# A change to a kernel

A Trainium2 kernel in raw Bass. Each change is traced through the code before it is run; then its result is given, and at the end why.

## The inputs

The reference program's inputs, by name, type and shape:

~~~text
L0_attn_x: float32 [4, 1024, 128]
L0_attn_W_in: float32 [128, 512]
L0_attn_conv_w: float32 [256, 4]
L0_attn_conv_b: float32 [256]
L0_attn_W_xproj: float32 [256, 40]
L0_attn_W_dt: float32 [8, 256]
L0_attn_b_dt: float32 [256]
L0_attn_A_log: float32 [256, 16]
L0_attn_D: float32 [256]
L0_attn_W_out: float32 [256, 128]
L0_ffn_wg: float32 [128, 8]
L0_ffn_w1: float32 [8, 128, 512]
L0_ffn_b1: float32 [8, 512]
L0_ffn_w2: float32 [8, 512, 128]
L0_ffn_b2: float32 [8, 128]
L1_attn_Wq: float32 [128, 128]
L1_attn_Wk: float32 [128, 128]
L1_attn_Wv: float32 [128, 128]
L1_attn_Wo: float32 [128, 128]
L1_attn_Wf1: float32 [128, 8]
L1_attn_Wf2: float32 [8, 128]
L1_attn_Wg1: float32 [128, 8]
L1_attn_Wg2: float32 [8, 128]
L1_attn_norm_weight: float32 [128]
L1_ffn_phi_w: float32 [2048, 128]
L1_ffn_phi_b: float32 [2048]
L1_ffn_expert_w: float32 [64, 128, 128]
L1_ffn_expert_b: float32 [64, 128]
~~~

## The kernel

This version passes the check below. Parts that the changes do not touch are left out, as marked.

~~~python
from contextlib import ExitStack
import numpy as np
import concourse.bass as bass
from concourse import mybir
F32 = mybir.dt.float32
BF16 = mybir.dt.bfloat16
U32 = mybir.dt.uint32
ALU = mybir.AluOpType
ACT = mybir.ActivationFunctionType
AX = mybir.AxisListType.X
P = 128
CHUNK = 512
EPS = 1e-5
LOWEST = -3.0e38
BATCH, TIME, D = 4, 1024, 128
TOKENS = BATCH * TIME
TILES = TOKENS // P
PER_BATCH = TIME // P
HALVES = TIME // CHUNK
# ... lines 20 to 28 left out
DI, DS, DCONV, RANK = 256, 16, 4, 8
DT = DI // P
CONV_PAD = DCONV - 1
LOW = 96 + RANK + 1
HEADS, HD = 16, 8
NEXP, PSLOT = 64, 32
SOFT = NEXP * PSLOT
ST = SOFT // P
EPT = P // PSLOT
NH = NEXP // 2
UNITS = 2 * TILES
RING = 4
HW = SOFT // 2
NA = 5
GROUP = 4
PUT = 8
ENGINES = 5
# ... lines 46 to 53 stand in the diff
NB = 4
ROUTES = ((0, 1), (1, 3), (3, 5), (5, 7), (7, 8))
R = len(ROUTES) + 1
CHOOSE, LOCATE = {2: 0, 4: 1, 6: 2}, {3: 0, 5: 1, 7: 2}
NKV = 8
ODD = 2
LEAD = 3
FIRST = 3
LAG = 3
SLOT_BANKS = (1, 2, 3, 0)
LAST_TOKENS = ((TILES - 4, TILES - 2), (TILES - 2, TILES - 1), (TILES - 1, TILES))
BY_DVE, BY_POOL = (2, 6), (0, 1, 3, 4, 5, 7)
def build(nc, a, out, disp, ytok, bvals, vrows, lrows):
    with ExitStack() as ctx:
        def sb(name, shape, dt=F32):
            return ctx.enter_context(nc.sbuf_tensor(name, shape, dt))
        sems = {}
        def sem(name):
            if name not in sems:
                sems[name] = ctx.enter_context(nc.semaphore(name))
            return sems[name]
# ... lines 75 to 85 left out
        def resident(name, shape, src, dt=F32):
            t = sb("c_" + name, shape, dt)
            full = t[tuple(slice(None) for _ in shape)]
            loads[name not in ("ident", "rev", "wg", "row_id")].append((full, src))
            return t
        ident = resident("ident", [P, P], a["k_ident"])
# ... lines 92 to 99 left out
        W_x = resident("W_x", [P, DT, RANK + 2 * DS], a["L0_attn_W_xproj"].rearrange("(k p) n -> p k n", p=P))
        W_dt = resident("W_dt", [P, DI], a["h_W_dt"])
        A_log = resident("A_log", [P, DT, DS], a["L0_attn_A_log"].rearrange("(k p) n -> p k n", p=P))
# ... lines 103 to 124 left out
        A_neg = sb("A_neg", [P, DT, DS])
        stats = sb("stats", [P, TILES, 6])
        ln_s = sb("ln_s", [P, 9, TILES])
        stage = sb("stage", [P, HALVES, CHUNK])
        ARENA = 120 * 256
        arena = sb("arena", [P, ARENA])
# ... lines 131 to 148 left out
        cut = Cut()
        cut.at = ARENA - 6 * P
# ... lines 151 to 155 left out
        cut = Cut()
# ... lines 157 to 159 left out
        dT = stage
# ... lines 161 to 169 left out
        rank = cut([K, TILES])
        put_at = cut([K * TILES], U32)
        empty = cut([YR, PER_CHUNK])
        carry = cut([E])
        y_at = cut([YR * PER_CHUNK], U32)
        blank = yg[:, :, :, :].rearrange("p a b d -> p (a b d)")[:, 0:8 * ROW]
        diag_g = cut([K * TILES, P])
        assert cut.at <= setup_at, (cut.at, setup_at)
        cut = Cut()
        dts = cut([BATCH, TIME])
        sp_relu = cut([SP, DT * CHUNK])
        uc = cut([DT, BATCH, TIME])
        zs = cut([DT, BATCH, TIME])
        delta = XN[:, :, :].rearrange("p a b -> p (a b)")[:, 0:BATCH * TIME]
        delta2 = cut([BATCH * TIME])
# ... lines 185 to 191 stand in the diff
        bcm = delta[:, 2304:2560].bitcast(BF16)
        cut.at = 0
        dtu = XT[:, 0:2, CONV_PAD:]
# ... lines 195 to 200 stand in the diff
        cut = Cut()
        cut.at += ODD
        q_s = cut([2, TIME])
        k_s = cut([2, TIME])
        cut.at += 8 - ODD
        vb = [cut([TIME]) for _ in range(NB - 1)]
        cut.at = NEXP * D + ST * D
        kv = [cut([TIME]) for _ in range(2)]
        kv += [XN[:, 8 * b:8 * (b + 1), :].rearrange("p a b -> p (a b)")[:, 0:TIME] for b in (2, 3)]
        cut.at += 2 * CHUNK
        rms = cut([2, CHUNK])
        nrm = cut([2, CHUNK])
        g_s = cut([2, TIME])
        late = [cut([TIME]) for _ in range(3)]
        head_sum = cut([HD, P])
# ... lines 216 to 222 left out
        sq = stage
        IN_COMBINE = 5
        cut = Cut()
# ... lines 226 to 238 left out
        cut.at = NEXP * D
        Yt = cut([ST, D])
        Lt = [cut([SOFT])]
        cut.at = eb_at
# ... lines 243 to 257 left out
        def pbank(i, n=1):
            return ps[:, i, :] if n == 1 else ps[:, i:i + n, :].rearrange("p a b -> p (a b)")
        LAST_BANKS = [[pbank(i) for i in (6, 0, 1, 7)], [pbank(i) for i in (2, 3, 4, 5)]]
        def normed(n, t):
            return XN[:, t, 0:D] if n == 3 else stage[:, t // PER_CHUNK % 2, D * (t % PER_CHUNK):D * (t % PER_CHUNK + 1)]
# ... lines 263 to 276 left out
        def weighed(g):
# ... lines 278 to 284 left out
        def loaded_rows(s, t):
            return 16 * (1 + SCANS // NB + (TILES + HD * BATCH) // NB * s + t // NB + 1)
# ... lines 287 to 299 left out
        def stage_end(eng, k):
            eng.drain().then_inc(sem("stage"), 1)
            eng.wait_ge(sem("stage"), ENGINES * (k - 1))
        def hold(eng, s, value):
            eng.wait_ge(s, value)
            if not isinstance(value, int):
                eng.nop(nofuse=True)
# ... lines 307 to 319 left out
        def nth(g, states):
            return g // DS * len(states) + states.index(g % DS)
        def unit(g):
            return g // (DT * DS), g // DS % DT, g % DS
        block = ctx.enter_context(nc.Block())
        @block.sync
        def _(sp_):
            def tokens_in(b):
                sp_.dma_start(X[:, PER_BATCH * b:PER_BATCH * (b + 1), :],
# ... lines 329 to 347 left out
            def experts(m, k):
# ... lines 349 to 362 left out
                def rows(chunk, c, turned):
                    if not below(turned, 1):
                        sp_.wait_ge(sem("d_T"), turned)
                        sp_.wait_ge(sem("y_at"), turned)
# ... lines 367 to 391 left out
            sp_.wait_ge(sem("gated"), CHUNKS)
# ... lines 393 to 399 left out
            for g in range(SCANS):
# ... lines 401 to 404 left out
                if n in POOL_STATES:
                    i = nth(g, POOL_STATES)
# ... lines 407 to 410 left out
                    sp_.dma_start(Cs[:, i % 2, :], bvals[DS + n, TIME * b:TIME * (b + 1)].partition_broadcast(P)).then_inc(sem(f"Cs{i % 2}"), 16)
            sp_.wait_ge(sem("scan_sum"), SCANS)
# ... lines 413 to 417 left out
            def soft(s):
                ebs = a["L1_ffn_expert_b"].rearrange("(s j) h -> j s h", j=EPT)
                def expert_weights(i):
# ... lines 421 to 423 left out
                    elif i < ST + EPT:
                        j = i - ST
                        sp_.dma_start(eb[PSLOT * j:PSLOT * (j + 1), :, :], ebs[j].partition_broadcast(PSLOT)).then_inc(sem("we"), 16)
                def load_rows(t):
# ... lines 428 to 430 left out
                    if t >= len(Lt):
                        sp_.wait_ge(sem("turned"), TURNED_STATES + 2 * (TILES * s + t - len(Lt) + 1))
                    elif q in (1, 2):
                        sp_.wait_ge(sem("xns"), TILES * s + TILES // 2 * q)
                    elif q == 3:
# ... lines 436 to 441 left out
                for u in range(UNITS):
# ... lines 443 to 447 left out
                    if u == UNITS // 2 + PER_BATCH:
# ... lines 449 to 453 left out
            for b in range(BATCH):
# ... lines 455 to 461 left out
                for v in range(HD):
                    n = HD * b + v
                    if n >= NB:
                        sp_.wait_ge(sem("scan_in"), SCANS + n + 1 - NB)
# ... lines 466 to 483 left out
        def _(pool):
# ... lines 485 to 517 left out
                store(E // 2 - 1, False, True)
                if m == 1:
                    stage_end(pool, k + 1)
            experts(0, 0)
            pool.wait_ge(sem("l2"), done(0, 4 * E // 2 - 1, PER_CHUNK - 1))
            pool.memset(dts[:, :, :], 0.0).then_inc(sem("ones"), 1)
            def step_size(v):
                b, h = v // 2, v % 2
                pool.wait_ge(sem("sp3"), v + 1)
                for d in range(DT):
                    part = slice(CHUNK * d, CHUNK * (d + 1))
                    pool.tensor_tensor(dlt[d][:, b * TIME + CHUNK * h:b * TIME + CHUNK * (h + 1)], sp_relu[:, v % SP, part],
                                       sp_ln[:, v % SP, part], ALU.add).then_inc(sem("delta"), 1)
            def input_term(g):
                b, d, n = unit(g)
# ... lines 533 to 542 stand in the diff
                i = nth(g, POOL_STATES)
                hold(pool, sem(f"Cs{i % 2}"), 16 * (i // 2 + 1))
                pool.tensor_tensor(w[g % NW], w[g % NW], Cs[:, i % 2, :], ALU.mult).then_inc(sem("term_pool"), 1)
            for v in range(CHUNKS - 1):
                step_size(v)
            input_term(0)
            input_term(1)
            step_size(CHUNKS - 1)
            pool.wait_ge(sem("delta"), DT * CHUNKS)
            for g in range(0, SCANS, 2):
                if g and (g - 1) % DS in POOL_STATES:
                    output_term(g - 1)
# ... lines 555 to 561 stand in the diff
                base = UNITS * s
                def normalise(u, r):
                    hold(pool, sem("rD"), u + 1)
                    if not below(u, RING):
                        hold(pool, sem("slotX"), u + 1 - RING)
                    pool.tensor_tensor(Dd[:, r, :].rearrange("p (n q) -> p n q", q=PSLOT),
                                       Ed[:, r, :].rearrange("p (n q) -> p n q", q=PSLOT),
                                       over(rD[:, r, :], PSLOT), ALU.mult).then_inc(sem("Dd"), 1)
                def shift(u, r):
                    hold(pool, sem("mD"), u + 1)
                    if not below(u, RING):
                        hold(pool, sem("Dd"), u + 1 - RING)
                    pool.tensor_tensor(Ed[:, r, PSLOT * NA:].rearrange("p (n q) -> p n q", q=PSLOT),
                                       Lc[:, r, PSLOT * NA:].rearrange("p (n q) -> p n q", q=PSLOT),
                                       over(mD[:, r, NA:], PSLOT), ALU.add).then_inc(sem("Es"), 1)
# ... lines 577 to 594 left out
            def product(n):
                b, v = n // HD, n % HD
                pool.wait_ge(sem(f"row_in{n % NB}"), 16 * (SCANS // NB + 2 + (TILES + n) // NB))
# ... lines 598 to 601 left out
                if n >= NKV:
                    pool.wait_ge(sem("scan_sum"), SCANS + n + 1 - NKV)
                pool.tensor_tensor(kv[n % NKV], k_s[:, b % 2, :], vb[n % NB], ALU.mult).then_inc(sem("scan_in"), 1)
            def query_term(n):
                if n % HD == 0:
                    pool.wait_ge(sem("kq"), 4 * (n // HD + 1))
                pool.wait_ge(sem("scan"), SCANS + n + 1)
# ... lines 609 to 632 left out
        def _(act):
# ... lines 634 to 651 left out
            def ln_copies(n, b, h, bank):
                c = 2 * b + h
                if n in KEPT:
                    hold(act, sem("ln_x"), 8 * n + c + 1)
                    act.activation(XN[:, ds(4 * c, 4), 0:D], stage[:, h, :].rearrange("p (j d) -> p j d", d=D),
                                   ACT.Copy).then_inc(sem("ln_keep"), 1)
                hold(act, sem("ln_T"), 8 * n + c + 1)
                rows = P - 1 if n == 3 else P
                act.activation(XT[0:rows, ds(b, 1), CONV_PAD + CHUNK * h:CONV_PAD + CHUNK * (h + 1)].rearrange("p a t -> p (a t)"),
                               pbank(bank)[0:rows, :], ACT.Copy).then_inc(sem("ln_XT"), 1)
# ... lines 662 to 667 left out
            def copy_u(v, b, h, first):
                for d in range(DT):
# ... lines 670 to 672 left out
                    act.activation(u_pad[:, d, CONV_PAD + CHUNK * h:CONV_PAD + CHUNK * (h + 1)], pbank(d), ACT.Copy)\
                        .then_inc(sem("u_sb"), 1)
            def first_taps(v, h):
                for d in range(DT):
# ... lines 677 to 679 left out
                    act.activation(cacc[:, d, :], tap(d, h, 0), ACT.Copy, scale=conv_w[:, d, 0:1]).then_inc(sem(f"tap{d}"), 1)
            def experts(m, k):
                hold(act, sem("gates"), 2 * m + 1)
                act.activation(g1[5], g1[4], ACT.Exp).then_inc(sem("g_exp"), 1)
                if m == 1:
                    for c in range(4):
                        act.wait_ge(sem("phi_ps"), c + 1)
                        act.activation(phiT[0:P - 1, CHUNK * c:CHUNK * (c + 1)], pbank(c)[0:P - 1, :], ACT.Copy)\
                            .then_inc(sem("prepared"), 1)
                if m == 0:
                    act.wait_ge(sem("consts1"), 16 * len(loads[1]))
                    chain(act.activation(A_neg[:, :, :], A_log[:, :, :], ACT.Exp))
                    chain(act.activation(A_neg[:, :, :], A_neg[:, :, :], ACT.Copy, scale=-1.0))
                hold(act, sem("gates"), 2 * m + 2)
                for q in range(K):
                    for t in range(TILES):
                        ins = act.activation(diag_g[:, K * t + q, :], ident[:, :], ACT.Copy, scale=gate[:, q, t:t + 1])
                ins.then_inc(sem("diag_g"), 1)
                def evac_T(v, c):
                    hold(act, sem("d_T"), v + 1)
                    act.activation(dT[:, c, :], pbank(c), ACT.Copy).then_inc(sem("dT"), 1)
# ... lines 701 to 750 left out
            def low_rank(v, b, h):
                hold(act, sem("bc_ps"), v + 1)
                act.activation(BCs[0:96, ds(b * TIME + CHUNK * h, CHUNK)], pbank(6 + h)[0:96, :], ACT.Copy).then_inc(sem("dts"), 1)
                if below(v, 1):
                    act.wait_ge(sem("ones"), 8)
                act.activation(dts[0:LOW, ds(b, 1), CHUNK * h:CHUNK * (h + 1)].rearrange("p a t -> p (a t)"),
                               pbank(6 + h)[0:LOW, :], ACT.Copy).then_inc(sem("dts"), 1)
# ... lines 758 to 764 left out
                act.activation(sp_ln[:, v % SP, :], sp_ln[:, v % SP, :], ACT.Ln, bias=1.0).then_inc(sem("sp3"), 1)
            def decay(g):
                b, d, n = unit(g)
                if g >= 2:
                    hold(act, sem("scan"), g - 1)
                if g % (DT * DS) == 0:
                    act.wait_ge(sem("delta"), DT * 2 * (b + 1))
                act.activation(pbank(4 - 2 * (g % 2), 2), dlt[d][:, TIME * b:TIME * (b + 1)], ACT.Exp, scale=A_neg[:, d, n:n + 1])\
                    .then_inc(sem("dA"), 1)
            def output_gates():
                act.wait_ge(sem("bc"), 1)
                act.activation(W_in[:, :], pbank(0), ACT.Copy).then_inc(sem("BCs"), 1)
            def skip(q):
                b, d = q // DT, q % DT
                if q:
                    act.wait_ge(sem("yz"), q)
# ... lines 781 to 797 stand in the diff
                softplus(v)
            decay(0)
            softplus(CHUNKS - 1)
            decay(1)
            output_gates()
# ... lines 803 to 817 stand in the diff
                    ln_copies(2, (c - 1) // 2, (c - 1) % 2, 6 if c > 1 else 0)
            ln_copies(2, BATCH - 1, 1, 6)
            stage_end(act, 2)
            experts(1, 2)
            def soft(s, k, beside=None, ahead=None):
                base = UNITS * s
                def copy_xt(t, r):
                    if not below(t, 2):
                        hold(act, sem("L"), base + 2 * t - 2)
                    act.activation(xts[:, r, :], XT[:, ds(t // PER_BATCH, 1), ds(CONV_PAD + (P * t) % TIME, P)]
                                   .rearrange("p a t -> p (a t)"), ACT.Copy).then_inc(sem("xts"), 1)
                def copy_xn(t, r):
                    if not below(t, 2):
                        hold(act, sem("slotX"), base + 2 * t - 2)
                    act.activation(xns[:, r, :], XN[:, ds(t, 1), 0:D].rearrange("p a d -> p (a d)"),
                                   ACT.Copy).then_inc(sem("xns"), 1)
                def copy_L(u, r):
# ... lines 835 to 839 left out
                    act.activation(Lc[:, r, :], pbank(2 * (r % 2), 2), ACT.Copy).then_inc(sem("Lc"), 1)
# ... lines 841 to 884 left out
                def exp_T(t, p):
                    v = first + t
                    act.wait_ge(sem("turned"), TURNED_STATES + 2 * v + p + 1)
# ... lines 888 to 893 left out
                def inverse_sum(t):
# ... lines 895 to 898 left out
                    if t >= len(Rz):
                        act.wait_ge(sem("weighed"), TURNED_STATES + v + 1 - len(Rz))
                    act.activation(Rz[t % len(Rz)], lnz, ACT.Exp, scale=-1.0).then_inc(sem("Rz"), 1)
                def copy_maxima(c):
# ... lines 903 to 905 left out
                    act.activation(mS, maxima_bank(c), ACT.Copy, scale=-1.0).then_inc(sem("mS"), 1)
                def fill(t, p):
# ... lines 908 to 913 left out
                    act.activation(pbank(2 * p, 2).rearrange("p (a b) -> p a b", b=P),
                                   mS[:, at:at + P].unsqueeze(1).to_broadcast([P, ST // 2, P]), ACT.Copy)\
# ... lines 916 to 933 left out
                for t in range(FIRST, TILES):
# ... lines 935 to 940 left out
                    elif t < TILES - 1:
# ... lines 942 to 957 left out
                act.activation(Wo[:, :], Wo[:, :], ACT.Copy, scale=norm_w[:, 0:1]).then_inc(sem("Wo_w"), 1)
# ... lines 959 to 969 left out
            def value_rows(x):
                if x >= 2:
                    act.preload_act_table(ACT.Sigmoid)
                for h in range(HALVES):
# ... lines 974 to 976 left out
                    act.activation(v_s[:, x % 2, CHUNK * h:CHUNK * (h + 1)], gla_bank(x, "v", h), ACT.Copy).then_inc(sem("v_s"), 1)
            def low_rows(x):
                for h in range(HALVES):
                    act.wait_ge(sem("low_ps"), 2 * x + h + 1)
                    act.activation(low[:, h, :], gla_bank(x, "low", h), ACT.Copy).then_inc(sem("low"), 1)
# ... lines 982 to 1002 left out
            def forget_bank(b):
                act.wait_ge(sem("fg"), 4 * b + 2)
                if b:
                    act.wait_ge(sem("scan"), SCANS + HD * b)
                else:
                    act.wait_ge(sem("kq"), 2)
                act.activation(pbank(0, 2), f_s, ACT.Copy).then_inc(sem("f_bank"), 1)
            def query_bank(b):
                act.wait_ge(sem("kq"), 4 * (b + 1))
                if b:
                    act.wait_ge(sem("term_dve"), DVE_TERMS + len(BY_DVE) * b)
                act.activation(pbank(2, 2), q_s[:, b % 2, :], ACT.Copy).then_inc(sem("q_bank"), 1)
# ... lines 1015 to 1030 left out
            def negated_means(at):
                chain(act.activation(ln_s[:, 6, at:at + 4], ln_s[:, 7, at:at + 4], ACT.Copy, scale=-1.0))
                for t in range(at, at + PER_CHUNK):
                    ins = act.activation(ln_s[:, 0, t:t + 1], ln_s[:, 4, t:t + 1], ACT.Copy, scale=ln_s[:, 6, t:t + 1])
# ... lines 1035 to 1043 left out
            def ln_turned(c):
                act.wait_ge(sem("ln_T"), 8 * 5 + c + 1)
                act.activation(XT[0:P - 1, c // 2, CONV_PAD + CHUNK * (c % 2):CONV_PAD + CHUNK * (c % 2 + 1)],
                               pbank(6 + c % 2)[0:P - 1, :], ACT.Copy)\
# ... lines 1048 to 1098 left out
            act.wait_ge(sem("scan_in"), SCANS + HD * BATCH)
            soft(1, 5, last_batch, third_batch)
        @block.vector
        def _(dve):
# ... lines 1103 to 1119 left out
            def ln_apply(n, c, h, tiles=PER_CHUNK):
# ... lines 1121 to 1127 left out
                for j in range(tiles):
                    row = normed(n, 4 * c + j) if n == 3 else stage[:, h, D * j:D * (j + 1)]
# ... lines 1130 to 1136 left out
            def choose(m, r, q=0):
# ... lines 1138 to 1151 left out
                if q == 0:
                    chain(dve.scalar_tensor_tensor(g8[2][:, ts, :], mq, LOWEST, src, ALU.mult, ALU.add))
            def locate(m, r, q=0):
# ... lines 1155 to 1161 left out
                chain(dve.tensor_tensor_scan(incl[:, 0:n * E], segments(n), pbank(5)[:, TILES * E:TILES * E + n * E], 0.0,
                                             ALU.mult, ALU.add))
                chain(dve.tensor_tensor(here, incl[:, 0:n * E].rearrange("p (e t) -> p t e", t=n),
                                        pbank(5)[:, 0:n * E].rearrange("p (t e) -> p t e", e=E), ALU.add))
                if r:
                    chain(dve.tensor_tensor(here, here, carry.unsqueeze(1).to_broadcast([P, n, E]), ALU.add))
                    chain(dve.tensor_tensor(carry, carry, by_e[:, :, n - 1], ALU.add))
# ... lines 1169 to 1171 left out
                dve.tensor_scalar(base[:, q, ts], rank[:, q, ts], -float(CAP), float(SLOTS - 1), ALU.mult, ALU.add)
                chain(dve.tensor_reduce(place[:, q, ts], here, AX, ALU.add))
                dve.tensor_scalar(far[:, q, ts], place[:, q, ts], CAP + 0.5, FAR, ALU.is_gt, ALU.mult)
                chain(dve.tensor_tensor(slot[:, q, ts], place[:, q, ts], base[:, q, ts], ALU.add))
                dve.tensor_tensor(put_at[:, TILES * q + PER_CHUNK * c0:TILES * q + PER_CHUNK * c1], slot[:, q, ts], far[:, q, ts],
                                  ALU.add).then_inc(sem("slots"), 1)
# ... lines 1178 to 1185 left out
            for c in range(CHUNKS):
# ... lines 1187 to 1189 left out
                if c == 1:
                    dve.wait_ge(sem("consts0"), 16 * len(loads[0]))
                    chain(dve.tensor_scalar(tri[:, :], tri_f, -1.0, None, ALU.add))
# ... lines 1193 to 1212 left out
            def experts(m, k):
# ... lines 1214 to 1218 left out
                chain(dve.tensor_scalar(den, e2, 1.0, None, ALU.add))
# ... lines 1220 to 1226 left out
                for g in range(TILES // PUT):
                    dve.wait_ge(sem(f"put{g}"), 16 * PUT * (K * m + 1))
                    ids = XN[:, PUT * g:PUT * (g + 1), D]
                    dve.tensor_scalar(ids, ids, 1.0, None, ALU.add).then_inc(sem("second"), 1)
                sbase = 16 * m
                def places(v, r, loaded, used):
# ... lines 1233 to 1238 left out
                    dve.scalar_tensor_tensor(y_at[:, PER_CHUNK * r:PER_CHUNK * (r + 1)], rows, -1.0, empty[:, r, :], ALU.add, ALU.add)\
                        .then_inc(sem("y_at"), 1)
                def add_bias(n, r, e):
                    dve.wait_ge(sem("l2"), done(m, n))
                    dve.tensor_tensor(yo[:, r, :, :], pbank(6 + r % 2).rearrange("p (j d) -> p j d", d=D),
                                      b2[:, ds(e, 1), :].to_broadcast([P, PER_CHUNK, D]), ALU.add).then_inc(sem("y_out"), 1)
                def add_bias_by_tile(n, r):
                    for j in range(PER_CHUNK):
                        dve.wait_ge(sem("l2"), done(m, n, j))
                        dve.tensor_tensor(yo[:, r, j, :], LAST_BANKS[n % 2][j][:, 0:D], b2[:, E - 1, :], ALU.add)\
                            .then_inc(sem("y_out"), 1)
                def chunks(i, first, last=False):
                    for r in range(YR):
                        p, c = r // 2, r % 2
                        v = sbase + 4 * i + r
                        for hb in (1, 3):
                            dve.wait_ge(sem("l1"), HB * v + hb + 1)
                            dve.tensor_scalar(hT[:, c, hb, :], pbank(2 + hb),
                                              b1[:, ds(2 * i + p, 1), hb:hb + 1].rearrange("p a b -> p (a b)"), 0.0,
                                              ALU.add, ALU.max).then_inc(sem("hT_dve"), 1)
                        if last and r == YR - 1:
                            add_bias_by_tile(4 * i + r - 1, r - 1)
                        elif not (first and r == 0):
# ... lines 1262 to 1273 left out
                for grp in range(TILES // GROUP):
                    dve.wait_ge(sem("y_sum"), 8 * m + grp + 1)
                    xb = X[:, GROUP * grp:GROUP * (grp + 1), :]
                    dve.tensor_tensor(xb, xb, weighed(grp).rearrange("p (j d) -> p j d", d=D), ALU.add)\
                        .then_inc(sem("gated"), 1)
                    dve.wait_ge(sem("gated"), 8 * m + grp + 1)
# ... lines 1280 to 1299 left out
            def project(b, first):
                for h in range(HALVES):
                    v = 2 * b + h
                    for j in range(1, DCONV):
                        for d in range(DT):
                            dve.wait_ge(sem(f"tap{d}"), 3 * v + j)
                            dve.scalar_tensor_tensor(cacc[:, d, :], tap(d, h, j), conv_w[:, d, j:j + 1], cacc[:, d, :],
                                                     ALU.mult, ALU.add).then_inc(sem(f"conv{d}" if j == DCONV - 1 else f"tap{d}"), 1)
# ... lines 1308 to 1310 left out
            def magnitude(v):
# ... lines 1312 to 1317 left out
                dve.scalar_tensor_tensor(sp_ln[:, v % SP, :], sp_relu[:, v % SP, :], -2.0, x, ALU.mult, ALU.add).then_inc(sem("sp1"), 1)
# ... lines 1319 to 1328 left out
            def spread_steps_times_u(q):
                b, d = q // DT, q % DT
                dve.wait_ge(sem("scan_in"), DS * (q - 1))
                dve.wait_ge(sem("scan_fill"), 2 * q - 1)
                dve.tensor_tensor(dtu[:, q % 2, :], pbank(0, 2), uc[:, d, b, :], ALU.mult).then_inc(sem("dtu"), 1)
            def scan(g):
                dve.wait_ge(sem("dA"), g + 1)
                dve.wait_ge(sem("scan_in"), g + 1)
                dve.tensor_tensor_scan(w[g % NW], pbank(4 - 2 * (g % 2), 2), w[g % NW], 0.0, ALU.mult, ALU.add)\
                    .then_inc(sem("scan"), 1)
            def output_term(g):
                dve.wait_ge(sem("scan"), g + 1)
                dve.wait_ge(sem("bc"), nth(g, DVE_STATES) + 2)
                dve.tensor_tensor(w[g % NW], w[g % NW], pbank(0, 2), ALU.mult).then_inc(sem("term_dve"), 1)
            def gated(q):
                b, d = q // DT, q % DT
                dve.wait_ge(sem("scan_sum"), DS * (q + 1))
                dve.tensor_tensor(uc[:, d, b, :], pbank(6, 2), zs[:, d, b, :], ALU.mult).then_inc(sem("yz"), 1)
            dve.wait_ge(sem("zs"), DT * CHUNKS)
            steps_times_u(0)
            steps_times_u(1)
# ... lines 1350 to 1362 stand in the diff
                xb = X[:, 4 * c:4 * (c + 1), :]
                chain(dve.tensor_tensor(xb, xb, projected(c).rearrange("p (j d) -> p j d", d=D), ALU.add))
                dve.nop().then_inc(sem("m_add"), 1)
                ln_statistics(2, c)
            add_and_measure(0)
            ln_apply(2, 0, 0)
            add_and_measure(1)
            gated(GROUPS - 1)
            number_rows()
            for c in range(2, CHUNKS):
                add_and_measure(c)
                if c in LOCATE:
                    locate(1, LOCATE[c])
                ln_apply(2, c - 1, (c - 1) % 2)
                if c in CHOOSE:
# ... lines 1378 to 1382 left out
            def soft(s, k, beside=None):
# ... lines 1384 to 1393 left out
                def sums(u, r):
                    dve.wait_ge(sem("Ed"), u + 1)
                    dve.tensor_reduce(sD[:, r, NA:], Ed[:, r, PSLOT * NA:].rearrange("p (n q) -> p n q", q=PSLOT), AX, ALU.add)\
# ... lines 1397 to 1423 left out
                def tree(t):
# ... lines 1425 to 1429 left out
                    chain(dve.tensor_tensor(sums8, E[:, 0:8, :], E[:, 8:16, :], ALU.add))
                    chain(dve.tensor_tensor(sums8[:, 0:4, :], sums8[:, 0:4, :], sums8[:, 4:8, :], ALU.add))
                    chain(dve.tensor_tensor(sums8[:, 0:2, :], sums8[:, 0:2, :], sums8[:, 2:4, :], ALU.add))
                    if t >= 2:
                        dve.wait_ge(sem("total"), v - 1)
                    dve.tensor_tensor(part[t % 2], sums8[:, 0, :], sums8[:, 1, :], ALU.add).then_inc(sem("tree"), 1)
                def weigh(t):
                    dve.wait_ge(sem("Rz"), first + t + 1)
                    dve.tensor_tensor(Ec[t % RING], Ec[t % RING], Rz[t % len(Rz)].unsqueeze(1).to_broadcast([P, ST, P]), ALU.mult)\
                        .then_inc(sem("weighed"), 1)
                def residual(t0, t1):
# ... lines 1441 to 1443 left out
                    dve.scalar_tensor_tensor(xb, token_bank(s, t0)[:, P * at:P * (at + t1 - t0)].rearrange("p (j d) -> p j d", d=D), 0.5,
                                             xb, ALU.mult, ALU.add).then_inc(sem("s_add"), 1)
# ... lines 1446 to 1466 left out
                for g in SLOT_BANKS:
# ... lines 1468 to 1472 left out
                    dve.tensor_tensor(Yt[:, 4 * g:4 * (g + 1), :], pbank(4 + g).rearrange("p (s h) -> p s h", h=D),
                                      eb[:, 4 * g:4 * (g + 1), :], ALU.add).then_inc(sem("Yt"), 1)
# ... lines 1475 to 1504 left out
            def scan(n):
# ... lines 1506 to 1508 left out
                dve.wait_ge(sem("scan_in"), SCANS + n + 1)
                dve.tensor_tensor_scan(kv[n % NKV], pbank(0, 2), kv[n % NKV], 0.0, ALU.mult, ALU.add)\
                    .then_inc(sem("scan"), 1)
            def query_term(n):
                dve.wait_ge(sem("scan"), SCANS + n + 1)
                dve.wait_ge(sem("q_bank"), n // HD + 1)
                dve.tensor_tensor(kv[n % NKV], kv[n % NKV], pbank(2, 2), ALU.mult).then_inc(sem("term_dve"), 1)
            def gated(y):
                dve.wait_ge(sem("scan_sum"), SCANS + HD * (y + 1))
                dve.tensor_tensor(og[:, y % 2, :], g_s[:, y % 2, :], pbank(4, 2), ALU.mult).then_inc(sem("og"), 1)
            def attended(c):
                dve.wait_ge(sem("a_out"), c + 1)
                xb = X[:, 4 * c:4 * (c + 1), :]
                dve.tensor_tensor(xb, xb, pbank(6 + c % 2).rearrange("p (j d) -> p j d", d=D), ALU.add).then_inc(sem("a_add"), 1)
# ... lines 1523 to 1534 left out
            for b in range(1, BATCH):
# ... lines 1536 to 1539 left out
                if b == BATCH - 1:
                    gated(b - 1)
# ... lines 1542 to 1544 left out
                if b < BATCH - 1:
                    gated(b - 1)
# ... lines 1547 to 1563 left out
            gated(3)
# ... lines 1565 to 1577 left out
        def _(pe):
            pe.wait_ge(sem("ones"), 7)
            pe.wait_ge(sem("consts0"), 16 * len(loads[0]))
            def warm(n):
                for _ in range(n):
                    pe.matmul(pbank(7)[:, 0:P], ident[:, :], ident[:, :], start=True, stop=True)
            def ln_turn(n, c, h, bank):
# ... lines 1585 to 1590 left out
                for j in range(PER_CHUNK):
                    row = normed(n, 4 * c + j) if n == 3 else stage[:, h, P * j:P * (j + 1)]
                    ins = pe.transpose(pbank(bank)[:, P * j:P * (j + 1)], row, ident[:, :])
                ins.then_inc(sem("ln_T"), 1)
            def gates(m, c):
# ... lines 1596 to 1599 left out
                for t in range(PER_CHUNK * c, PER_CHUNK * (c + 1)):
                    b, j = t // PER_BATCH, t % PER_BATCH
# ... lines 1602 to 1635 left out
            def experts(m, k):
                base = 16 * m
                def turn(v, c, loaded):
# ... lines 1639 to 1641 left out
                    for j in range(PER_CHUNK):
                        ins = pe.transpose(pbank(c)[:, P * j:P * (j + 1)], dtile[:, c, j, 0:D], ident[:, :])
# ... lines 1644 to 1688 left out
                def weigh(g):
                    pe.wait_ge(sem(f"got{g}"), 16 * (m + 1))
                    if g >= 4:
                        pe.wait_ge(sem("gated"), 8 * m + g - 3)
                    for j in range(GROUP):
                        t = GROUP * g + j
                        for q in range(K):
                            ins = pe.matmul(weighed(g)[:, P * j:P * (j + 1)], diag_g[:, K * t + q, :], yg[:, t, q, :],
# ... lines 1697 to 1716 left out
            def project(b, first):
                for h in range(HALVES):
                    v = 2 * b + h
                    if first and h == 0:
                        pe.wait_ge(sem("gated"), CHUNKS)
# ... lines 1722 to 1753 left out
            low_rank(CHUNKS - 1, BATCH - 1, 1)
            pe.wait_ge(sem("zs"), DT * CHUNKS)
            for v in range(1, CHUNKS):
                steps(v)
            pe.wait_ge(sem("sp1"), CHUNKS - 1)
            pe.wait_ge(sem("BCs"), CHUNKS)
            for j in range(TILES):
                ins = pe.matmul(pbank(0)[:, DS * j:DS * (j + 1)], BCs[0:96, P * j:P * (j + 1)], row32[:, DS:2 * DS], start=True, stop=True)
            ins.then_inc(sem("bc"), 1)
            def bank_free(g):
                if g == 0:
                    pe.wait_ge(sem("BCs"), CHUNKS + 1)
                elif (g - 1) % DS in DVE_STATES:
                    pe.wait_ge(sem("term_dve"), nth(g - 1, DVE_STATES) + 1)
                if g >= DS and g % DS == 6 and g // DS + 1 < GROUPS:
# ... lines 1769 to 1776 stand in the diff
                ins.then_inc(sem("turned"), 1)
# ... lines 1778 to 1791 stand in the diff
                ins.then_inc(sem("bc"), 1)
            def add(g):
                by_pool = g % DS in POOL_STATES
                pe.wait_ge(sem("term_pool" if by_pool else "term_dve"), nth(g, POOL_STATES if by_pool else DVE_STATES) + 1)
                for h in range(HALVES):
                    ins = pe.matmul(pbank(6 + h), ident[:, :], w[g % NW][:, CHUNK * h:CHUNK * (h + 1)],
                                    start=False, stop=(g % DS == DS - 1), skip_group_check=True)
                ins.then_inc(sem("scan_sum"), 1)
            def project_out(c):
                if c == 4:
                    pe.wait_ge(sem("ln_XT"), 8 * 2 + 1)
                if c >= 4:
                    pe.wait_ge(sem("m_add"), c - 3)
                for j in range(PER_CHUNK):
                    t = PER_CHUNK * c + j
                    at = P * (t % PER_BATCH)
                    for d in range(DT):
                        ins = pe.matmul(projected(c)[:, P * j:P * (j + 1)], uc[:, d, t // PER_BATCH, at:at + P], W_out[:, d, :],
                                        start=(d == 0), stop=(d == DT - 1))
# ... lines 1811 to 1829 stand in the diff
            gates(1, 0)
            stream(1, lambda c: ln_turn(2, c, c % 2, 6), project_ahead, 1)
            stage_end(pe, 2)
            pe.wait_ge(sem("consts1"), 16 * (len(loads[1]) + 1))
            for c in range(4):
                pe.matmul(pbank(c), center[:, :], phiT[:, CHUNK * c:CHUNK * (c + 1)], start=True, stop=True).then_inc(sem("phi_ps"), 1)
            pe.wait_ge(sem("prepared"), PHI_FOLDED)
            experts(1, 2)
            def soft(s, k, beside=None):
                base = UNITS * s
                pe.wait_ge(sem("consts1"), 16 * (len(loads[1]) + 2))
                pe.wait_ge(sem("x_one"), 16 * (s + 1))
                def logits(u, t, r):
                    h = r % 2
                    if h == 0:
# ... lines 1845 to 1888 left out
                def turn_maxima(c):
# ... lines 1890 to 1894 left out
                    for j in range(PER_CHUNK):
                        ins = pe.matmul(maxima_bank(c)[:, P * j:P * (j + 1)],
                                        mxW[:, j, :, :].rearrange("p a q -> p (a q)"), ident[:, :],
                                        start=(j == 0), stop=(j == PER_CHUNK - 1), is_transpose=True)
                    ins.then_inc(sem("mS_ps"), 1)
                def turn_logits(t):
                    v = first + t
                    pe.wait_ge(sem(f"row_in{t % len(Lt)}"), loaded_rows(s, t))
                    for p in range(2):
                        pe.wait_ge(sem("fill"), 2 * v + p + 1)
                        for j in range(8):
                            at = 8 * p + j
                            ins = pe.matmul(pbank(2 * p + j // 4)[:, P * (j % 4):P * (j % 4 + 1)],
                                            Lt[t % len(Lt)][:, P * at:P * (at + 1)], ident[:, :],
                                            start=False, stop=(j % 4 == 3), is_transpose=True, skip_group_check=True)
                        ins.then_inc(sem("turned"), 1)
# ... lines 1911 to 1920 left out
                def combine(t):
# ... lines 1922 to 1928 left out
                    pe.wait_ge(sem("weighed"), TURNED_STATES + v + 1)
# ... lines 1930 to 2013 left out
            def project_fg(x, j):
                for h in range(HALVES):
                    if x:
                        pe.wait_ge(sem("kq"), 4 * x + 2 * j + h + 1)
                    elif j == 0:
# ... lines 2019 to 2040 left out
            def turn(y):
                for h in range(HALVES):
# ... lines 2043 to 2048 left out
                    for j in range(PER_CHUNK):
                        ins = pe.transpose(pbank(6 + h)[:, P * j:P * (j + 1)], XN[:, 4 * c + j, 0:D], ident[:, :])
                    ins.then_inc(sem("ln_T"), 1)
            def sum_heads(n):
                b, v = n // HD, n % HD
                if v in BY_DVE:
                    pe.wait_ge(sem("term_dve"), DVE_TERMS + len(BY_DVE) * b + BY_DVE.index(v) + 1)
                else:
                    pe.wait_ge(sem("term_pool"), POOL_TERMS + len(BY_POOL) * b + BY_POOL.index(v) + 1)
# ... lines 2058 to 2062 left out
                ins.then_inc(sem("scan_sum"), 1)
# ... lines 2064 to 2138 left out
def kernel(**inputs):
# ... lines 2140 to 2166 left out
    bvals = nc.dram_tensor("state_gates", (2 * DS, TOKENS), F32, kind="Internal").ap()
# ... lines 2168 to 2172 left out
~~~

## The check

Each version is built for the chip and then run in the instruction-level simulator with its race detector on. The run must end, and the outputs must be finite and agree with the reference within bounds. A version can fail by a data race, a semaphore race, a deadlock, NaN or inf, wrong values, a read of memory that it has not written, or a refusal by the build. The simulator fills memory that was never written with NaN and refuses most reads of bytes that still belong to an earlier tile.

## Change 1, to the kernel above

~~~diff
--- before.py
+++ after.py
@@ -46,8 +46,8 @@
 KEPT = (0, 2)
 GROUPS = BATCH * DT
 SCANS = GROUPS * DS
-POOL_STATES, DVE_STATES = (1, 5, 7, 11, 15), (3, 9, 13)
-TURNED_STATES, POOL_TERMS, DVE_TERMS = SCANS // 2, GROUPS * len(POOL_STATES), GROUPS * len(DVE_STATES)
+TURNED, POOL_STATES, DVE_STATES = (0, 2, 4, 6, 8, 10, 12, 14, 15), (1, 3, 5, 9), (7, 11, 13)
+TURNED_STATES, POOL_TERMS, DVE_TERMS = GROUPS * len(TURNED), GROUPS * len(POOL_STATES), GROUPS * len(DVE_STATES)
 NW = 6
 YR = 4
 SP = 4
@@ -185,7 +185,6 @@
         BCs = cut([TOKENS], BF16)
         sp_ln = XT[:, :, CONV_PAD:]
         CT = W_in[:, :].rearrange("p (a n) -> p a n", n=DS)
-        turned = stage[:, :, :].rearrange("p h (j c) -> p (h j) c", c=P)
         u_pad = delta[:, 0:DT * (CONV_PAD + TIME)].rearrange("p (d t) -> p d t", d=DT)
         cacc = delta[:, 2560:2560 + DT * CHUNK].rearrange("p (d t) -> p d t", d=DT)
         bcf = delta[:, 3584:3584 + CHUNK]
@@ -195,6 +194,7 @@
         Cs = XT[:, 2:4, 1:1 + TIME]
         Bs = cut([NB, TIME])
         states = cut([NW - 2, TIME])
+        turned = [stage[:, :, :].rearrange("p h (j c) -> p (h j) c", c=P), cut([PER_BATCH, P])]
         w = [phiT[:, TIME * j:TIME * (j + 1)] for j in range(2)] + [states[:, j, :] for j in range(NW - 2)]
         dlt = [delta, delta2]
         BCf = dts[0:2 * DS, :, :].rearrange("p b t -> p (b t)")
@@ -533,10 +533,10 @@
                 hold(pool, sem("dtu"), g // DS + 1)
                 hold(pool, sem(f"row_in{g % NB}"), 16 * (g // NB + 2))
                 if g >= NW:
-                    if g % 2:
+                    if (g - NW) % DS in TURNED:
+                        hold(pool, sem("turned"), nth(g - NW, TURNED) + 1)
+                    else:
                         hold(pool, sem("scan_sum"), g + 1 - NW)
-                    else:
-                        hold(pool, sem("turned"), (g - NW) // 2 + 1)
                 pool.tensor_tensor(w[g % NW], dtu[:, g // DS % 2, :], Bs[:, g % NB, :], ALU.mult).then_inc(sem("scan_in"), 1)
             def output_term(g):
                 hold(pool, sem("scan"), g + 1)
@@ -555,7 +555,6 @@
                 if g + 2 < SCANS:
                     input_term(g + 2)
                     input_term(g + 3)
-            output_term(SCANS - 1)
             pool.drain().then_inc(sem("stage"), 1)
             experts(1, 2)
             def soft(s, k, beside=None):
@@ -781,17 +780,18 @@
                 act.activation(pbank(6, 2), uc[:, d, b, :], ACT.Copy, scale=D_skip[:, d:d + 1]).then_inc(sem("scan_fill"), 1)
             def step_sizes(q):
                 b, d = q // DT, q % DT
-                act.wait_ge(sem("weighed"), (DS * (q - 1) + 6) // 2)
+                act.wait_ge(sem("weighed"), nth(DS * (q - 1) + 4, TURNED) + 1)
                 act.activation(pbank(0, 2), dlt[d][:, TIME * b:TIME * (b + 1)], ACT.Copy).then_inc(sem("scan_fill"), 1)
             def weigh_turned(g):
                 b, d, n = unit(g)
-                if g:
-                    act.wait_ge(sem("scan_sum"), g - 1)
-                act.wait_ge(sem("turned"), g // 2 + 1)
+                i = nth(g, TURNED)
+                if i >= 2:
+                    act.wait_ge(sem("scan_sum"), DS * ((i - 2) // len(TURNED)) + TURNED[(i - 2) % len(TURNED)] + 1)
+                act.wait_ge(sem("turned"), i + 1)
                 if g == 0:
                     act.wait_ge(sem("BCs"), CHUNKS + 1)
                 for j in range(PER_BATCH):
-                    ins = act.activation(turned[:, j, :], pbank(j // 4)[:, P * (j % 4):P * (j % 4 + 1)], ACT.Copy,
+                    ins = act.activation(turned[i % 2][:, j, :], pbank(j // 4)[:, P * (j % 4):P * (j % 4 + 1)], ACT.Copy,
                                          scale=CT[:, PER_BATCH * b + j, n:n + 1])
                 ins.then_inc(sem("weighed"), 1)
             for v in range(CHUNKS - 1):
@@ -803,15 +803,21 @@
             act.wait_ge(sem("BCs"), CHUNKS)
             skip(0)
             for g in range(0, SCANS, 2):
-                if g + 2 < SCANS:
+                if g + 2 < SCANS and (g < DS or g % DS != 2):
                     decay(g + 2)
-                weigh_turned(g)
-                if g % DS == 0 and g:
+                if g and g % DS == 0:
+                    weigh_turned(g - 1)
+                    decay(g + 3)
+                    weigh_turned(g)
+                    decay(g + 4)
                     skip(g // DS)
-                if g >= DS and g % DS == 4 and g // DS + 1 < GROUPS:
-                    step_sizes(g // DS + 1)
-                if g + 3 < SCANS:
-                    decay(g + 3)
+                else:
+                    weigh_turned(g)
+                    if g >= DS and g % DS == 4 and g // DS + 1 < GROUPS:
+                        step_sizes(g // DS + 1)
+                    if g + 3 < SCANS:
+                        decay(g + 3)
+            weigh_turned(SCANS - 1)
             for c in range(CHUNKS):
                 ln_scale(2, c)
                 if c:
@@ -1350,13 +1356,13 @@
             for g in range(0, SCANS, 2):
                 q = g // DS
                 scan(g)
+                if q and g % DS == 2:
+                    gated(q - 1)
                 if g and (g - 1) % DS in DVE_STATES:
                     output_term(g - 1)
                 if q and g % DS == 6 and q + 1 < GROUPS:
                     spread_steps_times_u(q + 1)
                 scan(g + 1)
-                if q and g % DS == 0:
-                    gated(q - 1)
             dve.wait_ge(sem("scan_sum"), SCANS - 1)
             def add_and_measure(c):
                 dve.wait_ge(sem("m_out"), c + 1)
@@ -1769,8 +1775,9 @@
                     pe.wait_ge(sem("dtu"), g // DS + 2)
             def turn_state(g):
                 pe.wait_ge(sem("scan"), g + 1)
-                if g:
-                    pe.wait_ge(sem("weighed"), g // 2)
+                i = nth(g, TURNED)
+                if i:
+                    pe.wait_ge(sem("weighed"), i)
                 bank_free(g)
                 for j in range(PER_BATCH):
                     ins = pe.transpose(pbank(j // 4)[:, P * (j % 4):P * (j % 4 + 1)], w[g % NW][:, P * j:P * (j + 1)], ident[:, :])
@@ -1778,14 +1785,15 @@
             def add_turned(g):
                 if g % DS == 0:
                     pe.wait_ge(sem("scan_fill"), max(g // DS + 1, 2 * (g // DS)))
-                pe.wait_ge(sem("weighed"), g // 2 + 1)
+                i = nth(g, TURNED)
+                pe.wait_ge(sem("weighed"), i + 1)
                 for j in range(PER_BATCH):
-                    ins = pe.matmul(pbank(6 + j // 4)[:, P * (j % 4):P * (j % 4 + 1)], turned[:, j, :], ident[:, :],
+                    ins = pe.matmul(pbank(6 + j // 4)[:, P * (j % 4):P * (j % 4 + 1)], turned[i % 2][:, j, :], ident[:, :],
                                     start=False, stop=False, is_transpose=True, skip_group_check=True)
                 ins.then_inc(sem("scan_sum"), 1)
             def spread(g):
                 b, d, n = unit(g)
-                pe.wait_ge(sem("weighed"), g // 2 + 1)
+                pe.wait_ge(sem("weighed"), nth(g - 1, TURNED) + 1)
                 for h in range(HALVES):
                     ins = pe.matmul(pbank(h), row32[:, DS + n:DS + n + 1].to_broadcast([96, P]),
                                     BCs[0:96, TIME * b + CHUNK * h:TIME * b + CHUNK * (h + 1)], start=True, stop=True)
@@ -1811,19 +1819,23 @@
                 ins.then_inc(sem("m_out"), 1)
             for g in range(0, SCANS, 2):
                 turn_state(g)
-                if g:
+                if g and g % DS == 0:
+                    add_turned(g - 1)
+                elif g:
                     add(g - 1)
                 if (g + 1) % DS in DVE_STATES:
                     spread(g + 1)
                 if g == SCANS - 2:
                     pe.wait_ge(sem("scan"), SCANS - 1)
                     project_out(0)
+                if (g + 1) % DS in TURNED:
+                    turn_state(g + 1)
                 add_turned(g)
             def project_ahead(c):
                 for x in {1: (3,), 2: (4, 5), 3: (6,), 4: (7,)}.get(c, ()):
                     project_out(x)
+            add_turned(SCANS - 1)
             project_out(1)
-            add(SCANS - 1)
             ln_turn(2, 0, 0, 0)
             project_out(2)
             pe.wait_ge(sem("yz"), GROUPS)
~~~

### Trace

1. The hunks, in order.
- Constants: TURNED has 9 states, POOL_STATES 4, DVE_STATES 3. The totals become 72, 32 and 24.
- `turned` becomes a list of two buffers, `stage` and `cut([PER_BATCH, P])`, the latter cut after `states`.
- Pool: `input_term` now picks its semaphore by membership in TURNED, and the last `output_term` is gone.
- ACT: `step_sizes`, `weigh_turned` and the decay order change. The scaled copies alternate over `turned[i % 2]`.
- DVE: `gated(q - 1)` moves from g%16==0 after `scan(g+1)` to g%16==2 after `scan(g)`.
- PE: waits are indexed by `nth(g, TURNED)`. State 15 is transposed in the trip of state 14 and added in the next trip.

2. Counts. 9+4+3 = 16, and every state is in exactly one list. SCANS = 128, so `turned` and `weighed` reach 72 each. The later users wait `TURNED_STATES + ...`, with the new constant 72. `term_pool` ends at 32 and `term_dve` at 24, matching POOL_TERMS and DVE_TERMS. These close.

3. Does the group boundary lock up? Trip g=14:
- PE does turn_state(14), add(13), turn_state(15) with `weighed` >= 8 (weigh 14 gives 8), then add_turned(14).
- ACT does decay(16), weigh(14), decay(17). At g=16 it does decay(18) (`scan` >= 17), weigh(15) (`turned` >= 9, `scan_sum` >= 13), decay(19) (`scan` >= 18), weigh(16) (`turned` >= 10), decay(20) (`scan` >= 19), skip(1) (`yz` >= 1).
- PE at g=16: turn_state(16) needs `weighed` >= 9 from weigh(15). Then add_turned(15), then add_turned(16), which needs `scan_fill` >= 2 from skip(1).
- DVE: scan(16), scan(17), scan(18), gated(0) needing `scan_sum` >= 16 from add_turned(15), then scan(19).
No cycle: skip(1) needs gated(0), which needs add_turned(15), which needs only weigh(15).

4. Are decays issued once each? At g=16 the branch issues 18, 19, 20. At g=18 the first condition is false (18%16==2), so only decay(21) follows. At g=20: 22 and 23. At the last boundary g=112: 114, 115, 116. At g=126 none is left. Order is kept.

5. step_sizes. For q=2 it waits `weighed` >= nth(20)+1 = 12, met by weigh(20) just before it on ACT. turn_state(22) waits `dtu` through `bank_free`, so banks 0 and 1 hold the step sizes until DVE has read them. States 20 and 21 put no spread in between, since 5 is now a Pool state. This closes.

6. Spread and its bank. spread(7) waits `weighed` >= nth(6)+1 = 4, and turn_state(8) waits `term_dve` >= 1. For 11 and 13 the same holds at g=12 and 14. turn_state(15) follows turn_state(14) and waits for weigh(14). Closed.

7. Where does the new `turned[1]` lie? The second arena layout is `dts = cut([BATCH, TIME])` (4096 floats), `sp_relu = cut([SP, DT * CHUNK])` (4096), `uc = cut([DT, BATCH, TIME])` (8192), `zs` (8192), `delta2` (4096), `BCs` 4096 bf16 (2048 floats). The sum is 30720, exactly ARENA = 120*256. So the cutter, whose body is left out, must start at 0 and pack these without gaps for the passing version to fit. Therefore `uc` is floats 8192 to 16384.

8. After `cut.at = 0`: `Bs = cut([NB, TIME])` takes 0 to 4096 (over dts), and `states = cut([NW - 2, TIME])` takes 4096 to 8192 (over sp_relu, which is finished by then). The new `cut([PER_BATCH, P])` takes 1024 floats, 8192 to 9216. `uc[:, 0, 0, :]` is the first TIME floats of `uc`: 8192 to 9216. The two coincide exactly.

9. Is that part of `uc` dead while `turned[1]` is in use? It is group q=0 (b=0, d=0).
- `steps_times_u(0)` and `skip(0)` use it before the scans get going. `skip(0)` is earlier on ACT than weigh(2), the first odd i (i=1).
- `gated(0)` writes the result into it: `dve.tensor_tensor(uc[:, d, b, :], pbank(6, 2), zs[:, d, b, :], ALU.mult)`.
- `project_out(0)` and `project_out(1)` read `uc[:, d, t // PER_BATCH, at:at + P]` with b=0, after nearly all scans.
So it is live from gated(0) to the output projection.

10. Are gated(0) and the turned copies around it ordered? i=9 is g=16, and 9%2 = 1, so weigh_turned(16) on ACT writes floats 8192 to 9216. Its waits are `scan_sum` >= 15 (i-2 = 7 is state 14), `turned` >= 10, and decay(19)'s `scan` >= 18 before it. None of these comes from gated(0), which DVE issues after scan(18). In the other direction gated(0) waits `scan_sum` >= 16, from add_turned(15), which needs `weighed` >= 9 and not 10. scan(18) needs `dA` 19, from decay(18), issued before weigh_turned(16), and `scan_in` 19, from input_term(18), which holds on `turned` >= 7. So neither is ordered before the other: ACT and DVE write the same SBUF bytes with nothing between them. The Trainium skill states that engines run in parallel and only semaphores order them. add_turned(16) on PE, reading `turned[1]` once `weighed` is 10, is likewise unordered with gated(0)'s write: its own `scan_fill` >= 2 does wait for skip(1), hence `yz` 1.

11. Correction to step 10's last sentence: since `scan_fill` 2 follows `yz` 1, PE's read of `turned[1]` for g=16 is after gated(0). The ACT-DVE write pair stays unordered, as skip(1) is issued after weigh_turned(16) on ACT. PE then reads whichever write landed last.

12. What follows if the race is ignored? weigh_turned(20), i=11, again writes `turned[1]`, ordered after gated(0). So the gated values of group 0 are lost on every schedule, and project_out(0) and (1) multiply state data by W_out. Batch 0 is wrong, finite.

13. Remaining places. `stage` as `turned[0]` keeps its role. `weigh_turned` waits for the add two back (i-2), which frees the buffer. The final `add_turned(127)` comes before project_out(1), and gated(7) waits `scan_sum` 128. The loads of Cs in SP are partly left out; the visible index `nth(g, POOL_STATES)` agrees with Pool's.

14. Weighing: the space is taken from live `uc`. The first consequence met in the run is the unordered pair ACT weigh_turned(16) against DVE gated(0) on the same SBUF range, which the race detector should report. The overwritten group 0 would otherwise surface as wrong values at the end. The forecast is a data race, with wrong values as the alternative.

Verdict before the run: it fails with a data race (chance of passing: 4 in 100).

### Result

The version failed with a data race.

~~~text
RaceCondition: Single-core race (core 0)
WRITE(arena) without proper synchronization with prior op WRITE(arena) which is Activation instruction #378, but this WRITE is only synchronized with Activation instructions through #376.
Prior Instruction I-3998 : ACT Activation wait:S[turned]>=10 out=[dt.float32@arena_set+8192:[[30720, 128], [1, 128]]] in=[dt.float32@ps_set:[[4096, 128], [1, 128]], 0, dt.float32@c_W_in_set:[[512, 128], [1, 1]], 0] func=ActivationFunctionType.Copy 
Current Instruction I-8451 : DVE TensorTensor wait:S[scan_sum]>=16 out=[dt.float32@arena_set+8192:[[30720, 128], [1, 1024]]] in=[dt.float32@ps_set+3072:[[4096, 128], [1, 1024]], dt.float32@arena_set+16384:[[30720, 128], [1, 1024]]] op=AluOpType.mult  update:S[yz]++1
~~~

## Trying a fix

Steps 8 to 10 found this fault. ACT's write at `arena_set+8192` with `turned` >= 10 is `weigh_turned(16)` into `turned[1]`; DVE's write with `scan_sum` >= 16 is `gated(0)` into `uc[:, 0, 0, :]`. A repair needs dead space from state 16 on: `delta[:, 0:TIME]` is last read by `decay(15)`.

~~~diff
--- before.py
+++ after.py
@@ -195,5 +195,7 @@
         Bs = cut([NB, TIME])
         states = cut([NW - 2, TIME])
-        turned = [stage[:, :, :].rearrange("p h (j c) -> p (h j) c", c=P), cut([PER_BATCH, P])]
+        turned = [stage[:, :, :].rearrange("p h (j c) -> p (h j) c", c=P),
+                  uc[:, 0, 0, :].rearrange("p (j c) -> p j c", c=P),
+                  delta[:, 0:TIME].rearrange("p (j c) -> p j c", c=P)]
         w = [phiT[:, TIME * j:TIME * (j + 1)] for j in range(2)] + [states[:, j, :] for j in range(NW - 2)]
         dlt = [delta, delta2]
@@ -792,5 +794,6 @@
                     act.wait_ge(sem("BCs"), CHUNKS + 1)
                 for j in range(PER_BATCH):
-                    ins = act.activation(turned[i % 2][:, j, :], pbank(j // 4)[:, P * (j % 4):P * (j % 4 + 1)], ACT.Copy,
+                    ins = act.activation(turned[i % 2 * min(2, 1 + i // len(TURNED))][:, j, :],
+                                         pbank(j // 4)[:, P * (j % 4):P * (j % 4 + 1)], ACT.Copy,
                                          scale=CT[:, PER_BATCH * b + j, n:n + 1])
                 ins.then_inc(sem("weighed"), 1)
@@ -819,4 +822,5 @@
                         decay(g + 3)
             weigh_turned(SCANS - 1)
+            act.wait_ge(sem("scan_sum"), SCANS)
             for c in range(CHUNKS):
                 ln_scale(2, c)
@@ -1789,5 +1793,6 @@
                 pe.wait_ge(sem("weighed"), i + 1)
                 for j in range(PER_BATCH):
-                    ins = pe.matmul(pbank(6 + j // 4)[:, P * (j % 4):P * (j % 4 + 1)], turned[i % 2][:, j, :], ident[:, :],
+                    ins = pe.matmul(pbank(6 + j // 4)[:, P * (j % 4):P * (j % 4 + 1)],
+                                    turned[i % 2 * min(2, 1 + i // len(TURNED))][:, j, :], ident[:, :],
                                     start=False, stop=False, is_transpose=True, skip_group_check=True)
                 ins.then_inc(sem("scan_sum"), 1)
~~~

In group 0 the odd buffer stays in `uc`; `gated(0)` waits `scan_sum` 16, after PE's last read there. From i=9 it lies in `delta[:, 0:TIME]`, after `decay(15)`. That range is in `XN`, which `ln_copies(2, ...)` rewrites, so ACT first waits `scan_sum` 128; `add_turned(127)` needs nothing later from ACT, so no deadlock follows. The remaining risk is a left-out user of `XN` or a later fault hidden by the early stop; a pass is likely. Chance of passing: 82 in 100.

The patched version passed the check.

The pass confirms that placing the odd buffer in `uc` for group 0 and in `delta[:, 0:TIME]` from i = 9 removes the race; the patched version was not run on a chip. The alternation and state 15's transpose stay. The added ACT wait for `scan_sum` 128 was not tested alone: it gives up overlap of `ln_scale(2, 0)` with `add_turned(127)`, and may be more order than needed if left-out waits already cover it.

## Why change 1 failed

The rule that decides the case: a write through a new view over arena floats needs an order against every write and read of an older view there, and it must not fall between a write of that older view and the last read that needs its value. Before the change the one `turned` lay over `stage`, so no scaled copy touched `uc`, and `gated` could write it freely.

A chip would be harmed. The architecture page of the Trainium skill makes engines independent unless semaphores order them, and by the code `weigh_turned(20)`, after `yz` 1, overwrites the gated result that `project_out(0)` and `project_out(1)` read (not run).

The trace in hindsight. The forecast was right. Steps 7 and 8 decided it by placing the new buffer on the first floats of `uc`; step 10 named the very pair that the run reported. The outputs at 8192 and `zs` at 16384 fit the packing assumed over the left-out `Cut` body.

Step 10 is false in "likewise unordered with gated(0)'s write"; step 11 corrects it. Step 5's "now" misleads: 5 was in `POOL_STATES` before the change too, though its conclusion holds. The second fault of step 12, lost group 0 values, was not run; the patched version lacks it, as its odd copies leave `uc` before `gated(0)` writes there.

To carry over. When a change cuts a new buffer from an arena whose cursor was reset, add up its float range and check every older view over those floats: its writes and reads must be ordered against those of the new buffer, and no value that is still needed may be overwritten.
